# Last output tile of each half built in the shift buffer, with the x slots swapped between halves

A Trainium2 kernel in raw Bass, reviewed for correctness before it was run.

## The reference

~~~python
import numpy as np
import jax
import jax.numpy as jnp
def _softmax(x, axis=-1):
    return jax.nn.softmax(x, axis=axis)
def _gelu(x):
    return jax.nn.gelu(x, approximate=True)
def _silu(x):
    return jax.nn.silu(x)
def _sigmoid(x):
    return jax.nn.sigmoid(x)
def _layernorm(x, axis=-1, eps=1e-05):
    m = jnp.mean(x, axis=axis, keepdims=True)
    v = jnp.var(x, axis=axis, keepdims=True)
    return (x - m) / jnp.sqrt(v + eps)
def _scatter_add(tgt, idx, src, axis=0):
    return tgt.at[idx].add(src)
def _segment_sum(src, seg, n):
    return jax.ops.segment_sum(src, seg, n)
kernel_name = 'mk_rec_standalone_d1_rec_r8_756f7b'
def setup_inputs(seed: int=0):
    np.random.seed(seed)
    _w = jnp.asarray
    def _rec_inputs():
        import jax
        import jax.numpy as jnp
        _rk = jax.random.key(seed)
        r_x = -7.10856e-05 + 0.999911 * jax.random.normal(jax.random.fold_in(_rk, 1), (512, 512, 64), jnp.float32)
        return r_x
    r_x = _rec_inputs()
    def _L0_rec_setup():
        import jax, jax.numpy as jnp
        import numpy as np
        B, DIM, C = (256, 512, 64)
        INTER = DIM // 4
        EPS = 1e-05
        key = jax.random.key(seed)
        ks = jax.random.split(key, 14)
        def n(k, shape, scale=0.05):
            return jax.random.normal(k, shape, dtype=jnp.float32) * scale
        return {'x': jax.random.normal(ks[0], (B, DIM, C), dtype=jnp.float32), 'W1': n(ks[1], (C, INTER, DIM)), 'b1': n(ks[2], (C, INTER)), 'g1': 1.0 + n(ks[3], (C, INTER)), 'be1': n(ks[4], (C, INTER)), 'm1': n(ks[5], (C, INTER)), 'v1': jax.random.uniform(ks[6], (C, INTER), dtype=jnp.float32, minval=0.5, maxval=1.5), 'W2': n(ks[7], (C, DIM, INTER)), 'b2': n(ks[8], (C, DIM)), 'g2': 1.0 + n(ks[9], (C, DIM)), 'be2': n(ks[10], (C, DIM)), 'm2': n(ks[11], (C, DIM)), 'v2': jax.random.uniform(ks[12], (C, DIM), dtype=jnp.float32, minval=0.5, maxval=1.5)}
    _L0_rec_all = _L0_rec_setup()
    _L0_rec_in = {k: v for k, v in _L0_rec_all.items() if k in ('W1', 'b1', 'g1', 'be1', 'm1', 'v1', 'W2', 'b2', 'g2', 'be2', 'm2', 'v2')}
    del _L0_rec_all
    return {'r_x': r_x, 'L0_rec_W1': _L0_rec_in['W1'], 'L0_rec_b1': _L0_rec_in['b1'], 'L0_rec_g1': _L0_rec_in['g1'], 'L0_rec_be1': _L0_rec_in['be1'], 'L0_rec_m1': _L0_rec_in['m1'], 'L0_rec_v1': _L0_rec_in['v1'], 'L0_rec_W2': _L0_rec_in['W2'], 'L0_rec_b2': _L0_rec_in['b2'], 'L0_rec_g2': _L0_rec_in['g2'], 'L0_rec_be2': _L0_rec_in['be2'], 'L0_rec_m2': _L0_rec_in['m2'], 'L0_rec_v2': _L0_rec_in['v2']}
def reference(r_x, L0_rec_W1, L0_rec_b1, L0_rec_g1, L0_rec_be1, L0_rec_m1, L0_rec_v1, L0_rec_W2, L0_rec_b2, L0_rec_g2, L0_rec_be2, L0_rec_m2, L0_rec_v2):
    import jax
    import jax.numpy as jnp
    def _L0_rec_ref(x, W1, b1, g1, be1, m1, v1, W2, b2, g2, be2, m2, v2):
        import jax, jax.numpy as jnp
        import numpy as np
        B, DIM, C = (256, 512, 64)
        INTER = DIM // 4
        EPS = 1e-05
        h = jnp.einsum('bdc,cid->bci', x, W1) + b1[None]
        h = (h - m1[None]) * (g1[None] * jax.lax.rsqrt(v1 + EPS)[None]) + be1[None]
        h = jax.nn.relu(h)
        y = jnp.einsum('bci,cdi->bcd', h, W2) + b2[None]
        y = (y - m2[None]) * (g2[None] * jax.lax.rsqrt(v2 + EPS)[None]) + be2[None]
        w = jax.nn.sigmoid(jnp.transpose(y, (0, 2, 1)))
        return w
    y = _L0_rec_ref(r_x, L0_rec_W1, L0_rec_b1, L0_rec_g1, L0_rec_be1, L0_rec_m1, L0_rec_v1, L0_rec_W2, L0_rec_b2, L0_rec_g2, L0_rec_be2, L0_rec_m2, L0_rec_v2)
    return y
_drawn_inputs = setup_inputs
def setup_inputs(seed=0):
    import zlib
    import numpy as np
    out = dict(_drawn_inputs(seed))
    spreads = {}
    factors = {'L0_rec_b1': 5.659,
     'L0_rec_g1': 4.965,
     'L0_rec_be1': 5.899,
     'L0_rec_m1': 5.697,
     'L0_rec_g2': 200.0,
     'L0_rec_be2': 24.268,
     'L0_rec_v2': 21.836}
    for name, (base, spread) in spreads.items():
        noise = np.random.default_rng([zlib.crc32(name.encode()), seed]).standard_normal(out[name].shape)
        drawn = base * np.exp(spread * noise) if base else spread * noise
        out[name] = jnp.asarray(drawn.astype(out[name].dtype))
    for name, factor in factors.items():
        out[name] = (out[name] * factor).astype(out[name].dtype)
    return out
~~~

## The kernel before

This version passed the check below.

~~~python
import concourse.bass as bass
from concourse import mybir
from contextlib import ExitStack
def squeeze_expand_gate_kernel(nc, x, W1, b1, g1, be1, m1, v1, W2, b2, g2, be2, m2, v2, out):
    fp32, bf16 = mybir.dt.float32, mybir.dt.bfloat16
    ALU = mybir.AluOpType
    ACT = mybir.ActivationFunctionType
    P = nc.NUM_PARTITIONS
    EPS = 1e-5
    B, D, C = x.shape
    I = W1.shape[1]
    assert I == P and D % P == 0
    HALVES = 2
    TILES = B // (HALVES * P)
    CHUNKS = D // P
    BANK = 512
    GC = BANK // P
    GROUPS = C // GC
    LAST_T, LAST_J, LAST_G = TILES - 1, CHUNKS - 1, GROUPS - 1
    assert TILES == 2
    LOT = 2
    LOTS = GROUPS // LOT
    RAW = 4
    PIECES = 4
    LEAD = (LOT, RAW * LOT)
    PAIRS = C // 2
    PARTS = 3
    MM_BANKS = 4
    N_PHASE = CHUNKS * TILES * GROUPS
    N_ITEMS = CHUNKS * GROUPS
    with ExitStack() as ctx:
        def sb(name, shape, dt=fp32):
            return ctx.enter_context(nc.sbuf_tensor(name, shape, dt))
        def sem(name):
            return ctx.enter_context(nc.semaphore(name))
        h = sb("h", [P, C, TILES * P])
        wt = sb("wt", [P, C * P])
        wt_c = wt[:, :].rearrange("p (c n) -> p c n", c=C)
        spread = sb("spread", [P, C * P])
        shifts = spread[:, :].rearrange("p (g d c) -> p g d c", g=GROUPS, c=GC)
        slots = [sb(f"slot{t}", [P, P, C]) for t in range(TILES)]
        turned = [sb(f"turned{s}", [P, GC, P]) for s in range(2)]
        raw = [sb(f"raw{s}", [P, LOT * GC, P]) for s in range(RAW)]
        ident = sb("ident", [P, P])
        ones_at = sb("ones_at", [PARTS * PAIRS, PAIRS], bf16)
        s1t = sb("s1t", [P, C])
        t1t = sb("t1t", [P, C])
        s2t = sb("s2t", [P, CHUNKS, PAIRS, 2])
        t2p = sb("t2p", [PARTS * PAIRS, 2, D], bf16)
        R1, R2 = C, PARTS * PAIRS
        E2 = 2 * D
        tmp1 = h[:, C - 4:C, :].rearrange("p c b -> p (c b)")
        assert 7 * I <= 4 * TILES * P and 7 * E2 + E2 // 2 <= C * P
        prm1 = [tmp1[0:R1, k * I:(k + 1) * I] for k in range(7)]
        prm2 = [spread[0:R2, k * E2:(k + 1) * E2] for k in range(7)]
        part_bf = spread[0:R2, 7 * E2:7 * E2 + E2 // 2].bitcast(bf16)
        scale1, shift1, scale2 = prm1[1], prm1[0], prm2[1]
        psum = [ctx.enter_context(nc.psum_tensor(f"bank{k}", [P, BANK], fp32)) for k in range(8)]
        mm_bank = psum[0:MM_BANKS]
        turn_bank = psum[4:6]
        prep_bank1, spread_bank1 = [psum[6]], [psum[7]]
        prep_bank2, spread_bank2 = [psum[6], psum[4]], [psum[7], psum[5]]
        prep_bank0 = [psum[6], psum[7]]
        ident_made = sem("ident_made")
        params_loaded = [sem(f"params{k}_loaded") for k in (1, 2)]
        dve_step = sem("dve_step")
        root_asked = sem("root_asked")
        root_done = sem("root_done")
        bn1_worked = sem("bn1_worked")
        bn2_worked = sem("bn2_worked")
        bn_turned = sem("bn_turned")
        bn1_ready = sem("bn1_ready")
        bn2_ready = sem("bn2_ready")
        x_loaded = [sem(f"x_loaded{t}") for t in range(TILES)]
        raw_loaded = [sem(f"raw_loaded{s}") for s in range(RAW)]
        raw_scaled = sem("raw_scaled")
        turn_made = sem("turn_made")
        turn_copied = sem("turn_copied")
        prep_made = sem("prep_made")
        prep_copied = sem("prep_copied")
        spread_made = sem("spread_made")
        spread_copied = sem("spread_copied")
        group_made = sem("group_made")
        group_taken = sem("group_taken")
        relu_done = sem("relu_done")
        sigm_done = sem("sigm_done")
        stored = [[sem(f"stored{t}_{p}") for p in range(PIECES)] for t in range(TILES)]
        def products(half, phase, j, t, g):
            return (TILES * GROUPS) * j + (N_PHASE * (2 * half + phase) + t * GROUPS + g + 1)
        def turns(half, j, t, g):
            return (TILES * GROUPS) * j + (N_PHASE * half + t * GROUPS + g + 1)
        def items(half, phase, j, g):
            return GROUPS * j + (N_ITEMS * (2 * half + phase) + g + 1)
        def lots(half, phase, j, q):
            return LOTS * j + (N_ITEMS // LOT * (2 * half + phase) + q + 1)
        def spreads(half, j, g):
            return GROUPS * j + (N_ITEMS * half + g + 1)
        layer1, layer2 = (b1, g1, be1, m1, v1), (b2, g2, be2, m2, v2)
        block = ctx.enter_context(nc.Block())
        @block.sync
        def _(sp):
            def load_x(half, j, t, p):
                n = P // PIECES
                row = (half * TILES + t) * P
                sp.dma_start(slots[t][:, p * n:(p + 1) * n, :],
                             x[row:row + P, bass.ds(j * P + p * n, n), :]).then_inc(x_loaded[t], 16)
            def load_lot(half, phase, j, q):
                if type(j) is int and lots(half, phase, j, q) > RAW or type(j) is not int:
                    sp.wait_ge(prep_made, items(half, phase, j, LOT * (q - RAW) + LOT - 1))
                c = slice(q * LOT * GC, (q + 1) * LOT * GC)
                src = (W1[c, :, bass.ts(j, P)].rearrange("c i d -> i c d") if phase == 0 else
                       W2[c, bass.ts(j, P), :].rearrange("c d i -> d c i"))
                sp.dma_start(raw[q % RAW][:, :, :], src).then_inc(raw_loaded[q % RAW], 16)
            load_x(0, 0, 0, 0)
            for k in range(3, 5):
                sp.dma_start(prm1[k], layer1[k]).then_inc(params_loaded[0], 16)
            load_lot(0, 0, 0, 0)
            for p in range(1, PIECES):
                load_x(0, 0, 0, p)
            for q in range(1, LOTS - 2):
                load_lot(0, 0, 0, q)
            for p in range(PIECES):
                if p >= PIECES - 2:
                    load_lot(0, 0, 0, LOTS - PIECES + p)
                load_x(0, 0, LAST_T, p)
            for k in range(5):
                pairs = layer2[k].rearrange("(c two) d -> c (two d)", two=2)
                for part in range(PARTS):
                    sp.dma_start(prm2[k][part * PAIRS:(part + 1) * PAIRS], pairs).then_inc(params_loaded[1], 16)
            for half in range(HALVES):
                with sp.Fori(0, LAST_J) as j:
                    for q in range(RAW):
                        load_lot(half, 0, j + 1, q)
                    sp.wait_ge(turn_made, turns(half, j, 0, LAST_G))
                    for p in range(PIECES):
                        load_x(half, j + 1, 0, p)
                        load_lot(half, 0, j + 1, RAW + p)
                    sp.wait_ge(turn_made, turns(half, j, LAST_T, LAST_G))
                    for p in range(PIECES):
                        load_x(half, j + 1, LAST_T, p)
                with sp.Fori(0, CHUNKS) as k:
                    for q in range(LOTS):
                        load_lot(half, 1, k, q)
                if half < HALVES - 1:
                    for t in range(TILES):
                        for q in range(t * RAW, (t + 1) * RAW):
                            load_lot(half + 1, 0, 0, q)
                        for p in range(PIECES):
                            sp.wait_ge(stored[t][p], 16 * CHUNKS * (half + 1))
                            load_x(half + 1, 0, t, p)
        @block.gpsimd
        def _(pool):
            nc.gpsimd.memset(ident[:, :], 0.0).then_inc(ident_made, 1)
            pool.wait_ge(ident_made, 1)
            nc.gpsimd.affine_select(out=ident[:, :], in_=ident[:, :], compare_op=ALU.not_equal, fill=1.0,
                                    base=0, pattern=[[-1, P]], channel_multiplier=1).then_inc(ident_made, 1)
            def scale_lot(half, phase, j, q, scales):
                use = (LOTS // RAW) * (CHUNKS * (2 * half + phase)) + q // RAW + 1
                pool.wait_ge(raw_loaded[q % RAW], (16 * LOTS // RAW) * j + 16 * use)
                r = raw[q % RAW][:, :, :]
                nc.gpsimd.tensor_tensor(r, r, scales.unsqueeze(2).to_broadcast([P, LOT * GC, P]),
                                        ALU.mult).then_inc(raw_scaled, 1)
            pool.wait_ge(bn1_ready, 1)
            for half in range(HALVES):
                with pool.Fori(0, CHUNKS) as j:
                    for q in range(LOTS):
                        scale_lot(half, 0, j, q, s1t[:, q * LOT * GC:(q + 1) * LOT * GC])
                if half == 0:
                    pool.wait_ge(bn2_ready, 1)
                for k in range(CHUNKS):
                    for q in range(LOTS):
                        scale_lot(half, 1, k, q, s2t[:, k, :, :].rearrange("p c two -> p (c two)")
                                  [:, q * LOT * GC:(q + 1) * LOT * GC])
        @block.tensor
        def _(pe):
            def turn(half, j, t, g):
                if g == 0:
                    tiles = 16 * PIECES * (CHUNKS * half + 1)
                    pe.wait_ge(x_loaded[t], (16 * PIECES) * j + tiles)
                for c in range(GC):
                    tr = nc.tensor.transpose(turn_bank[g % 2][:, c * P:(c + 1) * P],
                                             slots[t][:, :, g * GC + c], ident[:, :])
                tr.then_inc(turn_made, 1)
            def prep(half, phase, j, g, banks):
                if g % LOT == 0:
                    pe.wait_ge(raw_scaled, lots(half, phase, j, g // LOT))
                if type(j) is not int or items(half, phase, j, g) > len(banks):
                    pe.wait_ge(prep_copied, items(half, phase, j, g - len(banks)))
                for c in range(GC):
                    tr = nc.tensor.transpose(banks[g % len(banks)][:, c * P:(c + 1) * P],
                                             raw[g // LOT % RAW][:, g % LOT * GC + c, :], ident[:, :])
                tr.then_inc(prep_made, 1)
            def spread_shifts(half, k, g, banks):
                if type(k) is not int or spreads(half, k, g) > len(banks):
                    pe.wait_ge(spread_copied, spreads(half, k, g - len(banks)))
                for n in range(GC // 2):
                    pair = g * GC // 2 + n
                    mm = nc.tensor.matmul(banks[g % len(banks)][:, n * 2 * P:(n + 1) * 2 * P],
                                          ones_at[:, pair:pair + 1].to_broadcast([R2, P]),
                                          t2p[:, :, bass.ts(k, P)], start=True, stop=True)
                mm.then_inc(spread_made, 1)
            def squeeze_tile(half, j, t, turn_next, between):
                for g in range(GROUPS):
                    if g < LAST_G:
                        turn(half, j, t, g + 1)
                    else:
                        turn_next()
                    pe.wait_ge(turn_copied, turns(half, j, t, g))
                    if t == 0:
                        pe.wait_ge(prep_copied, items(half, 0, j, g))
                    pe.wait_ge(group_taken, products(half, 0, j, t, g))
                    for c in range(GC):
                        mm = nc.tensor.matmul(mm_bank[g % MM_BANKS][:, c * P:(c + 1) * P],
                                              wt_c[:, g * GC + c, :], turned[g % 2][:, c, :],
                                              start=True, stop=True)
                    mm.then_inc(group_made, 1)
                    between(g)
            def expand_tile(half, k, t, between):
                pe.wait_ge(relu_done, GROUPS // 2 * (TILES * half + t + 1))
                for g in range(GROUPS):
                    if t == 0:
                        pe.wait_ge(prep_copied, items(half, 1, k, g))
                    pe.wait_ge(group_taken, products(half, 1, k, t, g))
                    for c in range(GC):
                        mm = nc.tensor.matmul(mm_bank[g % MM_BANKS][:, c * P:(c + 1) * P],
                                              h[:, g * GC + c, t * P:(t + 1) * P], wt_c[:, g * GC + c, :],
                                              start=True, stop=True)
                    mm.then_inc(group_made, 1)
                    between(g)
            def nothing(g=0):
                pass
            pe.wait_ge(ident_made, 2)
            pe.wait_ge(bn1_worked, 1)
            nc.tensor.transpose(mm_bank[0][:, 0:C], scale1, ident[0:R1, 0:R1])
            nc.tensor.transpose(mm_bank[0][:, C:2 * C], shift1, ident[0:R1, 0:R1]).then_inc(bn_turned, 1)
            for g in range(LEAD[0]):
                prep(0, 0, 0, g, prep_bank0)
            for half in range(HALVES):
                def squeeze_chunk(j, rest_of_first):
                    squeeze_tile(half, j, 0, lambda: turn(half, j, LAST_T, 0), rest_of_first)
                    squeeze_tile(half, j, LAST_T, lambda: turn(half, j + 1, 0, 0),
                                 lambda g: prep(half, 0, j + 1, g, prep_bank1))
                def rest_of_first(g):
                    if g + LEAD[half] < GROUPS:
                        prep(half, 0, 0, g + LEAD[half], prep_bank0)
                pe.wait_ge(prep_copied, items(half, 0, 0, LEAD[half] - 1))
                if half > 0:
                    pe.wait_ge(spread_copied, spreads(half - 1, LAST_J, LAST_G))
                turn(half, 0, 0, 0)
                squeeze_chunk(0, rest_of_first)
                with pe.Fori(1, LAST_J) as j:
                    squeeze_chunk(j, nothing)
                if half == 0:
                    pe.wait_ge(bn2_worked, 1)
                    pe.wait_ge(group_taken, products(0, 0, LAST_J, 0, MM_BANKS - 1))
                    for k in range(CHUNKS):
                        for two in range(2):
                            n = 2 * k + two
                            tr = nc.tensor.transpose(mm_bank[MM_BANKS - 1][:, n * PAIRS:(n + 1) * PAIRS],
                                                     scale2[0:PAIRS, two * D + k * P:two * D + (k + 1) * P],
                                                     ident[0:PAIRS, 0:PAIRS])
                    tr.then_inc(bn_turned, 1)
                    pe.wait_ge(bn2_ready, 1)
                squeeze_tile(half, LAST_J, 0, lambda: turn(half, LAST_J, LAST_T, 0), nothing)
                def first_of_phase2(g):
                    prep(half, 1, 0, g, prep_bank1)
                    spread_shifts(half, 0, g, spread_bank1)
                squeeze_tile(half, LAST_J, LAST_T, nothing, first_of_phase2)
                pe.wait_ge(prep_copied, items(half, 1, 0, LAST_G))
                pe.wait_ge(spread_copied, spreads(half, 0, LAST_G))
                with pe.Fori(0, LAST_J) as k:
                    expand_tile(half, k, 0, nothing)
                    def next_of_phase2(g):
                        prep(half, 1, k + 1, g, prep_bank2)
                        spread_shifts(half, k + 1, g, spread_bank2)
                    expand_tile(half, k, LAST_T, next_of_phase2)
                expand_tile(half, LAST_J, 0, nothing)
                def first_of_next_half(g):
                    if half < HALVES - 1 and g < LEAD[half + 1]:
                        prep(half + 1, 0, 0, g, prep_bank2)
                expand_tile(half, LAST_J, LAST_T, first_of_next_half)
        @block.scalar
        def _(act):
            for k in range(3):
                act.dma_start(prm1[k], layer1[k]).then_inc(params_loaded[0], 16)
            def root(layer, y):
                act.wait_ge(root_asked, layer)
                nc.scalar.activation(y, y, ACT.Sqrt).then_inc(root_done, 1)
            root(1, prm1[5])
            def copy_turned(half, j, t, g):
                act.wait_ge(turn_made, turns(half, j, t, g))
                nc.scalar.activation(turned[g % 2][:, :, :].rearrange("p c b -> p (c b)"),
                                     turn_bank[g % 2][:, :], ACT.Copy).then_inc(turn_copied, 1)
            def copy_prep(half, phase, j, g, banks):
                act.wait_ge(prep_made, items(half, phase, j, g))
                nc.scalar.activation(wt[:, g * BANK:(g + 1) * BANK], banks[g % len(banks)][:, :],
                                     ACT.Copy).then_inc(prep_copied, 1)
            def relu(half, t, g):
                act.wait_ge(group_taken, products(half, 0, LAST_J, t, g) + MM_BANKS)
                part = h[:, (g - 1) * GC:(g + 1) * GC, t * P:(t + 1) * P]
                nc.scalar.activation(part, part, ACT.Relu).then_inc(relu_done, 1)
            def sigmoid(half, k, t, g):
                act.wait_ge(group_taken, products(half, 1, k, t, g) + MM_BANKS)
                part = slots[t][:, :, (g - 1) * GC:(g + 1) * GC]
                nc.scalar.activation(part, part, ACT.Sigmoid).then_inc(sigm_done, 1)
            def turned_tile(half, j, t, turned_next, between):
                for g in range(GROUPS):
                    if g < LAST_G:
                        copy_turned(half, j, t, g + 1)
                    else:
                        turned_next()
                    between(g)
            def output_tile(half, k, t, between):
                for g in range(GROUPS):
                    between(g)
                    if g % 2 == 1 and g > 2:
                        sigmoid(half, k, t, g - 2)
                sigmoid(half, k, t, LAST_G)
                act.wait_ge(sigm_done, (GROUPS // 2 * TILES) * k + GROUPS // 2 * (TILES * CHUNKS * half + t + 1))
            def store(half, k, t, p):
                n = P // PIECES
                row = (half * TILES + t) * P
                act.dma_start(out[row:row + P, bass.ds(k * P + p * n, n), :],
                              slots[t][:, p * n:(p + 1) * n, :]).then_inc(stored[t][p], 16)
            def output_chunk(half, k, between, paced):
                output_tile(half, k, 0, nothing)
                for p in range(1 if paced else PIECES):
                    store(half, k, 0, p)
                def between_and_store(g):
                    between(g)
                    if paced and g % 3 == 2 and g // 3 + 1 < PIECES:
                        store(half, k, 0, g // 3 + 1)
                output_tile(half, k, LAST_T, between_and_store)
                for p in range(PIECES):
                    store(half, k, LAST_T, p)
            def nothing(g=0):
                pass
            for g in range(LEAD[0]):
                copy_prep(0, 0, 0, g, prep_bank0)
            for half in range(HALVES):
                def turned_chunk(j, rest_of_first, with_root2=False):
                    turned_tile(half, j, 0, lambda: copy_turned(half, j, LAST_T, 0), rest_of_first)
                    def next_of_phase1(g):
                        act.wait_ge(group_made, products(half, 0, j, LAST_T, g))
                        copy_prep(half, 0, j + 1, g, prep_bank1)
                        if with_root2 and g == 5:
                            root(2, prm2[5])
                    turned_tile(half, j, LAST_T, lambda: copy_turned(half, j + 1, 0, 0), next_of_phase1)
                def rest_of_first(g):
                    if g + LEAD[half] < GROUPS:
                        copy_prep(half, 0, 0, g + LEAD[half], prep_bank0)
                copy_turned(half, 0, 0, 0)
                turned_chunk(0, rest_of_first, with_root2=half == 0)
                with act.Fori(1, LAST_J) as j:
                    turned_chunk(j, nothing)
                def relus(t, g):
                    if g % 2 == 1 and g > 2:
                        relu(half, t, g - 2)
                    if g == LAST_G:
                        relu(half, t, g)
                def first_of_phase2(g):
                    act.wait_ge(group_made, products(half, 0, LAST_J, LAST_T, g))
                    copy_prep(half, 1, 0, g, prep_bank1)
                    relus(LAST_T, g)
                turned_tile(half, LAST_J, 0, lambda: copy_turned(half, LAST_J, LAST_T, 0), lambda g: relus(0, g))
                turned_tile(half, LAST_J, LAST_T, nothing, first_of_phase2)
                def next_of_phase2(g):
                    act.wait_ge(group_made, products(half, 1, k, LAST_T, g))
                    copy_prep(half, 1, k + 1, g, prep_bank2)
                def first_of_next_half(g):
                    if half < HALVES - 1 and g < LEAD[half + 1]:
                        act.wait_ge(group_made, products(half, 1, LAST_J, LAST_T, g))
                        copy_prep(half + 1, 0, 0, g, prep_bank2)
                with act.Fori(0, LAST_J) as k:
                    output_chunk(half, k, next_of_phase2, paced=True)
                output_chunk(half, LAST_J, first_of_next_half, paced=False)
            for t in range(TILES):
                for p in range(PIECES):
                    act.wait_ge(stored[t][p], 16 * CHUNKS * HALVES)
        @block.vector
        def _(dve):
            steps = [0]
            def step(instruction):
                steps[0] += 1
                instruction.then_inc(dve_step, 1)
                dve.wait_ge(dve_step, steps[0])
            def add_group(half, j, t, g, base):
                dve.wait_ge(group_made, products(half, 0, j, t, g))
                nc.vector.tensor_tensor(h[:, g * GC:(g + 1) * GC, t * P:(t + 1) * P],
                                        mm_bank[g % MM_BANKS][:, :].rearrange("p (c b) -> p c b", c=GC),
                                        base, ALU.add).then_inc(group_taken, 1)
            def so_far(t, g):
                return h[:, g * GC:(g + 1) * GC, t * P:(t + 1) * P]
            def shift1_of(g):
                return t1t[:, g * GC:(g + 1) * GC].unsqueeze(2).to_broadcast([P, GC, P])
            def copy_shifts(half, k, g, banks):
                dve.wait_ge(spread_made, spreads(half, k, g))
                nc.vector.tensor_copy(shifts[:, g, :, :],
                                      banks[g % len(banks)][:, :].rearrange("p (c d) -> p d c", c=GC)
                                      ).then_inc(spread_copied, 1)
            def output_tile(half, k, t, spread_next):
                if type(k) is int and k == 0:
                    dve.wait_ge(turn_made, turns(half, LAST_J, t, LAST_G))
                else:
                    for p in range(PIECES):
                        dve.wait_ge(stored[t][p], 16 * k + 16 * CHUNKS * half)
                for g in range(GROUPS):
                    if t == 0:
                        dve.wait_ge(spread_copied, spreads(half, k, g))
                    dve.wait_ge(group_made, products(half, 1, k, t, g))
                    nc.vector.tensor_tensor(slots[t][:, :, g * GC:(g + 1) * GC],
                                            mm_bank[g % MM_BANKS][:, :].rearrange("p (c d) -> p d c", c=GC),
                                            shifts[:, g, :, :], ALU.add).then_inc(group_taken, 1)
                    if spread_next and g > 0:
                        dve.wait_ge(group_taken, products(half, 1, k, t, g - 1) + MM_BANKS)
                        copy_shifts(half, k + 1, g - 1, spread_bank2)
                if spread_next:
                    dve.wait_ge(group_taken, products(half, 1, k, t, LAST_G) + MM_BANKS)
                    copy_shifts(half, k + 1, LAST_G, spread_bank2)
            b, g_, be, m, v, y, w = prm1
            dve.wait_ge(params_loaded[0], 16 * 5)
            step(nc.vector.tensor_scalar(v, v, EPS, None, ALU.add))
            nc.vector.reciprocal(y, v).then_inc(root_asked, 1)
            dve.wait_ge(root_done, 1)
            step(nc.vector.tensor_tensor(w, y, y, ALU.mult))
            step(nc.vector.tensor_tensor(w, w, v, ALU.mult))
            step(nc.vector.tensor_scalar(w, w, -0.5, 1.5, ALU.mult, ALU.add))
            step(nc.vector.tensor_tensor(y, y, w, ALU.mult))
            step(nc.vector.tensor_tensor(g_, g_, y, ALU.mult))
            step(nc.vector.tensor_tensor(b, b, m, ALU.subtract))
            step(nc.vector.tensor_tensor(b, b, g_, ALU.mult))
            nc.vector.tensor_tensor(b, b, be, ALU.add).then_inc(bn1_worked, 1)
            dve.wait_ge(bn_turned, 1)
            nc.vector.tensor_copy(s1t[:, :], mm_bank[0][:, 0:C]).then_inc(bn1_ready, 1)
            nc.vector.tensor_copy(t1t[:, :], mm_bank[0][:, C:2 * C]).then_inc(bn1_ready, 1)
            dve.wait_ge(bn1_ready, 2)
            dve.sem_inc(group_taken, MM_BANKS)
            def layer2_step(n):
                b, g_, be, m, v, y, w = prm2
                quarter = E2 // 4
                if n == 0:
                    dve.wait_ge(params_loaded[1], 16 * 5 * PARTS)
                    step(nc.vector.tensor_scalar(v, v, EPS, None, ALU.add))
                if n < 4:
                    inv = nc.vector.reciprocal(y[:, n * quarter:(n + 1) * quarter], v[:, n * quarter:(n + 1) * quarter])
                    if n == 3:
                        inv.then_inc(root_asked, 1)
                elif n == 4:
                    dve.wait_ge(root_done, 2)
                    step(nc.vector.tensor_tensor(w, y, y, ALU.mult))
                elif n == 5:
                    step(nc.vector.tensor_tensor(w, w, v, ALU.mult))
                elif n == 6:
                    step(nc.vector.tensor_scalar(w, w, -0.5, 1.5, ALU.mult, ALU.add))
                elif n == 7:
                    step(nc.vector.tensor_tensor(y, y, w, ALU.mult))
                elif n == 8:
                    step(nc.vector.tensor_tensor(g_, g_, y, ALU.mult))
                elif n == 9:
                    step(nc.vector.tensor_tensor(b, b, m, ALU.subtract))
                elif n == 10:
                    step(nc.vector.tensor_tensor(b, b, g_, ALU.mult))
                elif n == 11:
                    step(nc.vector.tensor_tensor(b, b, be, ALU.add))
                elif n - 12 < PARTS:
                    rows = slice((n - 12) * PAIRS, (n - 11) * PAIRS)
                    step(nc.vector.tensor_copy(part_bf, b))
                    step(nc.vector.tensor_copy(t2p[rows].rearrange("p two d -> p (two d)"), part_bf[rows]))
                    step(nc.vector.tensor_tensor(b, b, part_bf, ALU.subtract))
                else:
                    dve.wait_ge(ident_made, 2)
                    for part in range(PARTS):
                        rows = slice(part * PAIRS, (part + 1) * PAIRS)
                        last = nc.vector.tensor_copy(ones_at[rows], ident[rows, rows])
                    last.then_inc(bn2_worked, 1)
            assert GROUPS >= 13 + PARTS
            for half in range(HALVES):
                for t in range(TILES):
                    for g in range(GROUPS):
                        add_group(half, 0, t, g, shift1_of(g))
                        if half == 0 and t == LAST_T:
                            layer2_step(g)
                with dve.Fori(1, LAST_J) as j:
                    for t in range(TILES):
                        for g in range(GROUPS):
                            add_group(half, j, t, g, so_far(t, g))
                if half == 0:
                    dve.wait_ge(bn_turned, 2)
                    nc.vector.tensor_copy(s2t[:, :, :, :].rearrange("p k c two -> p k two c"),
                                          mm_bank[MM_BANKS - 1][:, 0:CHUNKS * C].rearrange(
                                              "p (k two c) -> p k two c", k=CHUNKS, two=2)
                                          ).then_inc(bn2_ready, 1)
                else:
                    dve.wait_ge(group_taken, products(half - 1, 1, LAST_J, LAST_T, LAST_G) + MM_BANKS)
                for t in range(TILES):
                    for g in range(GROUPS):
                        add_group(half, LAST_J, t, g, so_far(t, g))
                        if t == LAST_T:
                            copy_shifts(half, 0, g, spread_bank1)
                for t in range(TILES):
                    output_tile(half, 0, t, t == LAST_T)
                with dve.Fori(1, LAST_J) as k:
                    for t in range(TILES):
                        output_tile(half, k, t, t == LAST_T)
                for t in range(TILES):
                    output_tile(half, LAST_J, t, False)
_INS = ["r_x", "L0_rec_W1", "L0_rec_b1", "L0_rec_g1", "L0_rec_be1", "L0_rec_m1", "L0_rec_v1",
        "L0_rec_W2", "L0_rec_b2", "L0_rec_g2", "L0_rec_be2", "L0_rec_m2", "L0_rec_v2"]
def kernel(**inputs):
    import numpy as _np
    import concourse.bacc as _bacc
    from concourse import mybir as _mybir
    from concourse.bass_utils import run_bass_kernel_spmd as _run
    nc = _bacc.Bacc("TRN2", target_bir_lowering=False, num_devices=1, dynamic_dma_scratch_size=1024)
    arrays, args = {}, []
    for name in _INS:
        a = _np.ascontiguousarray(inputs[name])
        arrays[name] = a
        args.append(nc.dram_tensor(name, a.shape, _mybir.dt.from_np(a.dtype), kind="ExternalInput").ap())
    shape = inputs["r_x"].shape
    args.append(nc.dram_tensor("out", shape, _mybir.dt.float32, kind="ExternalOutput").ap())
    squeeze_expand_gate_kernel(nc, *args)
    return _run(nc, [arrays], core_ids=[0]).results[0]["out"]
~~~

## The change

The change lets the second half's x loads begin earlier at the half boundary. The last output tile of a half (chunk `LAST_J`, tile `LAST_T`) is computed in place in the shift buffer, which takes the same `[P, d, c]` layout as a slot. That frees one slot a whole chunk sooner. The two slots swap roles in the second half, so tile 0 loads into the slot released first, and the waits on `stored` are adjusted to match.

~~~diff
--- before.py
+++ after.py
@@ -35,11 +35,11 @@
             return ctx.enter_context(nc.semaphore(name))
         h = sb("h", [P, C, TILES * P])
         wt = sb("wt", [P, C * P])
         wt_c = wt[:, :].rearrange("p (c n) -> p c n", c=C)
-        spread = sb("spread", [P, C * P])
-        shifts = spread[:, :].rearrange("p (g d c) -> p g d c", g=GROUPS, c=GC)
-        slots = [sb(f"slot{t}", [P, P, C]) for t in range(TILES)]
+        spread = sb("spread", [P, P * C])
+        shifts = spread[:, :].rearrange("p (d c) -> p d c", c=C)
+        slots = [sb(f"slot{s}", [P, P, C]) for s in range(TILES)]
         turned = [sb(f"turned{s}", [P, GC, P]) for s in range(2)]
         raw = [sb(f"raw{s}", [P, LOT * GC, P]) for s in range(RAW)]
         ident = sb("ident", [P, P])
         ones_at = sb("ones_at", [PARTS * PAIRS, PAIRS], bf16)
@@ -84,8 +84,12 @@
         group_taken = sem("group_taken")
         relu_done = sem("relu_done")
         sigm_done = sem("sigm_done")
         stored = [[sem(f"stored{t}_{p}") for p in range(PIECES)] for t in range(TILES)]
+        def x_tile(half, t):
+            return slots[(t + half) % TILES]
+        def out_tile(half, k, t):
+            return shifts if type(k) is int and k == LAST_J and t == LAST_T else x_tile(half, t)
         def products(half, phase, j, t, g):
             return (TILES * GROUPS) * j + (N_PHASE * (2 * half + phase) + t * GROUPS + g + 1)
         def turns(half, j, t, g):
             return (TILES * GROUPS) * j + (N_PHASE * half + t * GROUPS + g + 1)
@@ -101,9 +105,9 @@
         def _(sp):
             def load_x(half, j, t, p):
                 n = P // PIECES
                 row = (half * TILES + t) * P
-                sp.dma_start(slots[t][:, p * n:(p + 1) * n, :],
+                sp.dma_start(x_tile(half, t)[:, p * n:(p + 1) * n, :],
                              x[row:row + P, bass.ds(j * P + p * n, n), :]).then_inc(x_loaded[t], 16)
             def load_lot(half, phase, j, q):
                 if type(j) is int and lots(half, phase, j, q) > RAW or type(j) is not int:
                     sp.wait_ge(prep_made, items(half, phase, j, LOT * (q - RAW) + LOT - 1))
@@ -144,10 +148,11 @@
                 if half < HALVES - 1:
                     for t in range(TILES):
                         for q in range(t * RAW, (t + 1) * RAW):
                             load_lot(half + 1, 0, 0, q)
+                        before = CHUNKS * half + (LAST_J if t == 0 else CHUNKS)
                         for p in range(PIECES):
-                            sp.wait_ge(stored[t][p], 16 * CHUNKS * (half + 1))
+                            sp.wait_ge(stored[LAST_T - t][p], 16 * before)
                             load_x(half + 1, 0, t, p)
         @block.gpsimd
         def _(pool):
             nc.gpsimd.memset(ident[:, :], 0.0).then_inc(ident_made, 1)
@@ -178,9 +183,9 @@
                     tiles = 16 * PIECES * (CHUNKS * half + 1)
                     pe.wait_ge(x_loaded[t], (16 * PIECES) * j + tiles)
                 for c in range(GC):
                     tr = nc.tensor.transpose(turn_bank[g % 2][:, c * P:(c + 1) * P],
-                                             slots[t][:, :, g * GC + c], ident[:, :])
+                                             x_tile(half, t)[:, :, g * GC + c], ident[:, :])
                 tr.then_inc(turn_made, 1)
             def prep(half, phase, j, g, banks):
                 if g % LOT == 0:
                     pe.wait_ge(raw_scaled, lots(half, phase, j, g // LOT))
@@ -300,9 +305,9 @@
                 part = h[:, (g - 1) * GC:(g + 1) * GC, t * P:(t + 1) * P]
                 nc.scalar.activation(part, part, ACT.Relu).then_inc(relu_done, 1)
             def sigmoid(half, k, t, g):
                 act.wait_ge(group_taken, products(half, 1, k, t, g) + MM_BANKS)
-                part = slots[t][:, :, (g - 1) * GC:(g + 1) * GC]
+                part = out_tile(half, k, t)[:, :, (g - 1) * GC:(g + 1) * GC]
                 nc.scalar.activation(part, part, ACT.Sigmoid).then_inc(sigm_done, 1)
             def turned_tile(half, j, t, turned_next, between):
                 for g in range(GROUPS):
                     if g < LAST_G:
@@ -320,9 +325,9 @@
             def store(half, k, t, p):
                 n = P // PIECES
                 row = (half * TILES + t) * P
                 act.dma_start(out[row:row + P, bass.ds(k * P + p * n, n), :],
-                              slots[t][:, p * n:(p + 1) * n, :]).then_inc(stored[t][p], 16)
+                              out_tile(half, k, t)[:, p * n:(p + 1) * n, :]).then_inc(stored[t][p], 16)
             def output_chunk(half, k, between, paced):
                 output_tile(half, k, 0, nothing)
                 for p in range(1 if paced else PIECES):
                     store(half, k, 0, p)
@@ -394,24 +399,26 @@
             def shift1_of(g):
                 return t1t[:, g * GC:(g + 1) * GC].unsqueeze(2).to_broadcast([P, GC, P])
             def copy_shifts(half, k, g, banks):
                 dve.wait_ge(spread_made, spreads(half, k, g))
-                nc.vector.tensor_copy(shifts[:, g, :, :],
+                nc.vector.tensor_copy(shifts[:, :, g * GC:(g + 1) * GC],
                                       banks[g % len(banks)][:, :].rearrange("p (c d) -> p d c", c=GC)
                                       ).then_inc(spread_copied, 1)
             def output_tile(half, k, t, spread_next):
                 if type(k) is int and k == 0:
                     dve.wait_ge(turn_made, turns(half, LAST_J, t, LAST_G))
+                elif type(k) is int and k == LAST_J and t == LAST_T:
+                    dve.wait_ge(group_taken, products(half, 1, k, 0, LAST_G) + MM_BANKS)
                 else:
                     for p in range(PIECES):
                         dve.wait_ge(stored[t][p], 16 * k + 16 * CHUNKS * half)
                 for g in range(GROUPS):
                     if t == 0:
                         dve.wait_ge(spread_copied, spreads(half, k, g))
                     dve.wait_ge(group_made, products(half, 1, k, t, g))
-                    nc.vector.tensor_tensor(slots[t][:, :, g * GC:(g + 1) * GC],
+                    nc.vector.tensor_tensor(out_tile(half, k, t)[:, :, g * GC:(g + 1) * GC],
                                             mm_bank[g % MM_BANKS][:, :].rearrange("p (c d) -> p d c", c=GC),
-                                            shifts[:, g, :, :], ALU.add).then_inc(group_taken, 1)
+                                            shifts[:, :, g * GC:(g + 1) * GC], ALU.add).then_inc(group_taken, 1)
                     if spread_next and g > 0:
                         dve.wait_ge(group_taken, products(half, 1, k, t, g - 1) + MM_BANKS)
                         copy_shifts(half, k + 1, g - 1, spread_bank2)
                 if spread_next:
@@ -490,9 +497,10 @@
                                           mm_bank[MM_BANKS - 1][:, 0:CHUNKS * C].rearrange(
                                               "p (k two c) -> p k two c", k=CHUNKS, two=2)
                                           ).then_inc(bn2_ready, 1)
                 else:
-                    dve.wait_ge(group_taken, products(half - 1, 1, LAST_J, LAST_T, LAST_G) + MM_BANKS)
+                    for p in range(PIECES):
+                        dve.wait_ge(stored[LAST_T][p], 16 * CHUNKS * half)
                 for t in range(TILES):
                     for g in range(GROUPS):
                         add_group(half, LAST_J, t, g, so_far(t, g))
                         if t == LAST_T:
~~~

## The check

The check is the build for the chip, then a run in the instruction-level simulator with its race detector on. The run must end, and the outputs must be finite and agree with the reference within bounds. The ways it can end:

A. it passes
B. a data race: two accesses to the same memory (SBUF, PSUM or DRAM) that nothing orders, a PSUM bank conflict among them
C. a semaphore race: a wait that different increments can meet, or an increment or clear that is not ordered with a wait and can change what the wait sees
D. deadlock or hang: instructions wait on each other for ever, whether the build finds the cycle, the simulator stops, or the run times out
E. NaN or inf turns up in an output or on the way
F. wrong values: finite, but they differ from the reference by more than the check allows
G. a read of memory that was never written or still holds another tile's data, or an access out of bounds
H. the build refuses the kernel: no space, an operand or instruction that the hardware rules do not allow, or a check of the builder such as low-precision accumulation
I. the chip stops the program with an error

## The review, before the run

Sizes: `TILES=2`, `CHUNKS=4`, `GROUPS=16`, `LAST_J=3`. `x_tile(0,t)` is `slots[t]` and `x_tile(1,t)` is `slots[1-t]`.

**Shift buffer, in-place tile.** At k=3, t=1 the vector engine reads and writes `shifts[:, :, g*GC:(g+1)*GC]` through identical access patterns, so the add is elementwise in place.
- The t=0 reads of the same shifts are closed by `dve.wait_ge(group_taken, products(half, 1, k, 0, LAST_G) + MM_BANKS)`.
- The `copy_shifts` writes for k=3 were waited for at t=0 through `spread_copied`.
- The sigmoid waits for `group_taken`, and the store follows the `sigm_done` wait.
- The next overwrite is half 1's `copy_shifts`. It sits behind `stored[LAST_T][p] >= 64`, which is all four stores of half 0. Safe.

**Layout.** Shift groups are now interleaved by column instead of contiguous. `copy_shifts` for g-1 and the add for g touch disjoint elements. The slots were already shared this way between the vector and scalar engines. The `prm2` scratch underneath is dead by then: `bn_turned >= 2`, `root_done >= 2` and the `step` waits cover it. Safe.

**Slots in half 1.**
- Tile 1 loads into `slots[0]` after `stored[0][p] >= 64`, which is every store from that slot. Safe.
- Output k=0 waits for `turn_made` on the same logical tile, which maps to the same slot. Safe.
- k=1 and k=2 wait for 80 and 96 on `stored[t][p]`. Each later store on that semaphore follows the wait. Safe.

**Semaphore `stored[1][p]` in half 0: the least trusted place.** Tile 0 of half 1 loads into `slots[1]` after `sp.wait_ge(stored[LAST_T - t][p], 16 * before)` with `before = 3`, so the threshold is 48. That is meant to say that the store of k=2, t=1 has finished. The store of k=3, t=1 adds 16 to the same semaphore.

In the old code, the add for k=3, t=1 waited for `stored[1][p] >= 48`. The fourth store could therefore not be issued until the third had landed. The new `elif` replaces that wait with `group_taken`.

Looking for another edge from store k=2 to store k=3 on t=1:
- The vector engine waits only for `stored[0][p] >= 48` at k=3, t=0. That is another semaphore and another DMA.
- The scalar engine issues both stores without waiting on any `stored` semaphore until the kernel's end.
- SP's own wait gates only the half 1 loads, which the half 0 outputs do not wait for.

So both stores may be in flight on one semaphore. The Trainium skill's DMA: Bandwidth & Descriptors page says a DMA's 16 increments come from engines that finish independently. It also says a wait at a lower multiple can be met by a later DMA's early increments. For example, 32 + 10 from k=2 + 6 from k=3 gives 48 while parts of k=2 are still being read from `slots[1]`. `load_x` would then overwrite them.

In simulated time two tiles of adds separate the stores, so values should come out right. The ordering is still not proven, and an ordering checker can object to a wait that either store can feed. Elsewhere no intermediate wait shares a semaphore with an unordered DMA. `x_loaded` and `params_loaded` are awaited at full totals, and each `raw_loaded` reload is gated by `prep_made`.

The final `stored >= 128` wait and half 1's `>= 64` wait are full totals, so they are unaffected.

**Deadlock.** SP's new waits are satisfied no later than the old ones. The vector engine's `stored >= 64` depends on stores that the scalar engine issues before half 1. No cycle.

**Build and numerics.** Buffer sizes are unchanged, the patterns stay three-dimensional and fp32, and the arithmetic is the same.

The main doubt is whether the detector treats DMAs of one issuing queue as completing in order. If it does, this passes.

Chances: A 0.30, B 0.07, C 0.57, D 0.01, E 0.01, F 0.02, G 0.01, H 0.01, I 0.00.

Forecast: C

## The result

The version failed with a semaphore race.

~~~text
SemaphoreRace: Activation (I-6170) increments semaphore 132:stored1_0 from 48 to 64 and is not ordered after SP (I-300)'s wait for it >= 48, which can be met by Activation (I-6090) (incremented it to 48) and also by this update: on hardware the wait may pass after either.
~~~

## The repair

A later version passed the same check. Against the failing version:

~~~diff
--- before.py
+++ after.py
@@ -85,10 +85,13 @@
         relu_done = sem("relu_done")
         sigm_done = sem("sigm_done")
         stored = [[sem(f"stored{t}_{p}") for p in range(PIECES)] for t in range(TILES)]
+        last_stored = [sem(f"last_stored{p}") for p in range(PIECES)]
         def x_tile(half, t):
             return slots[(t + half) % TILES]
         def out_tile(half, k, t):
             return shifts if type(k) is int and k == LAST_J and t == LAST_T else x_tile(half, t)
+        def stores(half, k, t):
+            return 16 * k + 16 * ((CHUNKS if t < LAST_T else LAST_J) * half + 1)
         def products(half, phase, j, t, g):
             return (TILES * GROUPS) * j + (N_PHASE * (2 * half + phase) + t * GROUPS + g + 1)
         def turns(half, j, t, g):
@@ -149,9 +152,8 @@
                     for t in range(TILES):
                         for q in range(t * RAW, (t + 1) * RAW):
                             load_lot(half + 1, 0, 0, q)
-                        before = CHUNKS * half + (LAST_J if t == 0 else CHUNKS)
                         for p in range(PIECES):
-                            sp.wait_ge(stored[LAST_T - t][p], 16 * before)
+                            sp.wait_ge(stored[LAST_T - t][p], stores(half, LAST_J - 1 if t == 0 else LAST_J, LAST_T - t))
                             load_x(half + 1, 0, t, p)
         @block.gpsimd
         def _(pool):
@@ -325,8 +327,9 @@
             def store(half, k, t, p):
                 n = P // PIECES
                 row = (half * TILES + t) * P
-                act.dma_start(out[row:row + P, bass.ds(k * P + p * n, n), :],
-                              out_tile(half, k, t)[:, p * n:(p + 1) * n, :]).then_inc(stored[t][p], 16)
+                tile = out_tile(half, k, t)
+                act.dma_start(out[row:row + P, bass.ds(k * P + p * n, n), :], tile[:, p * n:(p + 1) * n, :]
+                              ).then_inc(last_stored[p] if tile is shifts else stored[t][p], 16)
             def output_chunk(half, k, between, paced):
                 output_tile(half, k, 0, nothing)
                 for p in range(1 if paced else PIECES):
@@ -381,7 +384,9 @@
                 output_chunk(half, LAST_J, first_of_next_half, paced=False)
             for t in range(TILES):
                 for p in range(PIECES):
-                    act.wait_ge(stored[t][p], 16 * CHUNKS * HALVES)
+                    act.wait_ge(stored[t][p], stores(HALVES - 1, LAST_J - t, t))
+            for p in range(PIECES):
+                act.wait_ge(last_stored[p], 16 * HALVES)
         @block.vector
         def _(dve):
             steps = [0]
@@ -410,7 +415,7 @@
                     dve.wait_ge(group_taken, products(half, 1, k, 0, LAST_G) + MM_BANKS)
                 else:
                     for p in range(PIECES):
-                        dve.wait_ge(stored[t][p], 16 * k + 16 * CHUNKS * half)
+                        dve.wait_ge(stored[t][p], stores(half, k, t) - 16)
                 for g in range(GROUPS):
                     if t == 0:
                         dve.wait_ge(spread_copied, spreads(half, k, g))
@@ -499,7 +504,7 @@
                                           ).then_inc(bn2_ready, 1)
                 else:
                     for p in range(PIECES):
-                        dve.wait_ge(stored[LAST_T][p], 16 * CHUNKS * half)
+                        dve.wait_ge(last_stored[p], 16 * half)
                 for t in range(TILES):
                     for g in range(GROUPS):
                         add_group(half, LAST_J, t, g, so_far(t, g))
~~~

## Which parts matter

Each of these was run through the same check:

- only the part of the repair at lines 88 to 88 (from `def x_tile(half, t):`) of the failing version: failed with a semaphore race, as before
- only the part of the repair at lines 92 to 92 (from `def products(half, phase, j, t, g):`) of the failing version: failed with a semaphore race, as before
- the repair without its part at lines 152 to 154 (from `before = CHUNKS * half + (LAST_J if t == 0 else CHUNKS)`) of the failing version: passed the check
- the repair without its part at lines 328 to 329 (from `act.dma_start(out[row:row + P, bass.ds(k * P + p * n, n), :],`) of the failing version: failed with a semaphore race, as before
- the repair without its part at lines 384 to 384 (from `act.wait_ge(stored[t][p], 16 * CHUNKS * HALVES)`) of the failing version: deadlocked ("DeadlockException: Deadlock detected! / simulate(): machine quiescent with 5 timeline(s) still parked — deadlock: /   core 0 I-6986: parked on SemWait { wait: SyncWait { sync_type: semaphore, id: 132, ant_name: Some("stored1_0"), wait_mode: sem_ge_imm, wait_value: Some(128), wait_reg: None }, receive_overhead_ns: 4 }")
- the repair without its part at lines 413 to 502 (from `dve.wait_ge(stored[t][p], 16 * k + 16 * CHUNKS * half)`) of the failing version: deadlocked ("DeadlockException: Deadlock detected! / simulate(): machine quiescent with 53 timeline(s) still parked — deadlock: /   core 0 I-4248: parked on DeviceAcquire { device: Engine { engine: PE, component: WAIT_STAGE }, role: OTHER, parts: DeviceParts { mask: 65535, mode: 0 } }")

## Why

**The fault.** Two lines of the change act together. The vector engine's new branch, `elif type(k) is int and k == LAST_J and t == LAST_T:`, waits on `group_taken` instead of on `stored[t][p]`. SP's new wait, `sp.wait_ge(stored[LAST_T - t][p], 16 * before)`, uses `before = 3` for `t == 0` in half 0, so it asks `stored[1][p]` for 48.

**The arithmetic.** In half 0, `store(half, k, t, p)` adds 16 to `stored[1][p]` for each k.
- The stores of k = 0, 1 and 2 bring it to 16, 32 and 48.
- The store of k = 3 brings it to 64.

The first three cannot overlap, because the vector engine waits for `16 * k` before the adds of k = 1 and k = 2. Before the change it also waited for 48 before the adds of k = 3, t = 1. That tile is now built in `shifts`, so the wait went.

Nothing else orders the store of k = 3 after the landing of the store of k = 2, or after SP's wait. The scalar engine issues both and waits on `stored` only at the end of the kernel. The waits on `stored[0][p]` concern other DMAs.

This is the tool's message: I-6090 took `stored1_0` to 48, I-6170 takes it from 48 to 64, and SP's wait for 48 can be met by either. SP then runs `load_x(half + 1, 0, t, p)` into `slots[1]`, which the store of k = 2 reads.

In the version before, SP waited for 64, the full total of the half.

**What removes it.** The deciding part is in `store`: `last_stored[p] if tile is shifts else stored[t][p]`. Without it the same kind of race stays. It needs the `last_stored` semaphores, but declaring them alone changes nothing.

This is a cure. In half 0, `stored[1][p]` now goes only to 16, 32 and 48, and the stores that take it to 32 and 48 are gated by the vector engine's waits for 16 and 32. The next increment comes from half 1's k = 0 store. That store depends on the x loads which SP issues after its wait.

`last_stored[p]` is also gated. The vector engine waits for 16 before half 1's `LAST_J` adds, so half 1's store to 32 comes later.

**What follows from the new counts.**
- The final wait must fall from 128 to 96 for t = 1, because only 2 × 3 stores remain there. Without that part the run parked on `stored1_0` at 128.
- The vector waits must change too. Left as it was, `dve.wait_ge(stored[LAST_T][p], 16 * CHUNKS * half)` asks for 64 in half 1 while the count stands at 48. The store that would raise it comes from half 1's k = 0 output tile, which stands later in the vector engine's code. The printed line of that deadlock names only PE, so this waiter is derived from the code.

**What has nothing to do with it.** The rewritten SP wait gives `stores(0, 2, 1)` = 48 and `stores(0, 3, 0)` = 64, the same numbers as before. The repair passes without it. The helper `stores` alone changes nothing.

**Not settled.** No run shows whether putting the vector engine's wait for 48 back, with the shared semaphore kept, would satisfy the checker. The message names one semaphore; the other pieces have the same code.

## On a chip

It could do harm. The Trainium skill's DMA: Bandwidth & Descriptors page says that a DMA's engines finish independently and that early increments of a later DMA can fill the count, so 48 may be reached while part of the k = 2 store still reads `slots[1]`, and the x load would overwrite those bytes. Two tiles of sigmoids lie between the two stores in the scalar engine's code, which makes the overlap less likely; no chip run is shown.

## The review in hindsight

The review was right about the letter, the semaphore and the two DMAs. The deciding step compared what the replaced branch used to guarantee with what the new one guarantees: "The new `elif` replaces that wait with `group_taken`." It then looked for another edge from the k = 2 store to the k = 3 store, found the candidates on `stored[0][p]`, on the scalar engine and on SP, and closed each one.

It also set SP's new threshold of 48 against a running total that goes on to 64, which is the pair of numbers in the tool's message. Its open doubt, whether the detector takes DMAs from one issuing queue as ordered, is answered by the run: the two Activation stores were not treated as ordered for SP's wait. There is no real flaw to name.

## What to carry to other kernels

When a buffer moves elsewhere and its reuse wait is dropped, check what else that wait ordered: here it also kept two DMAs on one semaphore from being in flight together. A wait at an intermediate multiple of 16 is sound only if no DMA beyond the count waited for can be issued on that semaphore before all the counted ones have landed. Giving the moved tile's stores their own semaphore was part of the cure here, but the waits on the new semaphore need the same check, and every wait on the old semaphore must then be recounted; two of the partial repairs deadlocked for want of that.
